# A change to a kernel

A Trainium2 kernel in raw Bass. Each change is traced through the code before it is run; then its result is given, and at the end why.

## The kernel

This version passes the check below. Parts that the changes do not touch are left out, as marked.

~~~python
from contextlib import ExitStack
import concourse.bass as bass
import numpy as np
from concourse import mybir
P = 128
BANK = 512
ALU = mybir.AluOpType
ACT = mybir.ActivationFunctionType
AX = mybir.AxisListType
F32 = mybir.dt.float32
F32R = mybir.dt.float32r
BF16 = mybir.dt.bfloat16
I32 = mybir.dt.int32
# ... lines 14 to 33 left out
):
    B, S, D = x_in.shape
    IT = w1.shape[0]
    INTER = IT * P
    RANK = c2_w.shape[0]
    DH = wo.shape[0]
    E = experts
    R = a_w.shape[2] - E
    SEG = 32
    KD = D // P
# ... lines 44 to 50 stand in the diff
    EPS = 1e-5
    QK_SCALE = float(DH) ** -0.5
    Q = P // 4
    assert D == BANK and S == BANK and DH == P and RANK <= Q and E <= Q and R * 2 == P and IT % 2 == 0
    x_rows = x_in.rearrange("b (t p) d -> b p t d", p=P)
    out_rows = out.rearrange("b (t p) d -> b p t d", p=P)
    mid = nc.dram_tensor("mid_state", (B, S, D), F32, kind="Internal").ap()
    mid_rows = mid.rearrange("b (t p) d -> b p t d", p=P)
    ctx = ExitStack()
    with ctx:
        def sem(name):
            return ctx.enter_context(nc.semaphore(name))
        class Span:
            def __init__(self, start):
                self.start = self.end = start
            def take(self, name, shape, dt=F32):
                t = nc.alloc_sbuf_tensor_at(name, shape, dt, offset=self.end)
                size = int(np.prod(shape[1:])) * mybir.dt.size(dt)
                self.end += -(-size // 32) * 32
                return t
        def raw_at(name, shape, offset):
# ... lines 72 to 83 stand in the diff
        xT_hi = both.take("xT_hi", [P, KD, S], F32R)
        xT_lo = both.take("xT_lo", [P, KD, S], F32R)
        bn = both.take("bn", [P, TT, 6])
        mean_var = both.take("mean_var", [P, TT, 2])
        rstd = both.take("rstd", [P, TT])
        bias_a = both.take("bias_a", [P, D])
        bias_b = both.take("bias_b", [P, D])
        bqkv_col = both.take("bqkv_col", [P, 3])
        comb = both.take("comb", [P, TT, 2 * Q])
# ... lines 93 to 104 left out
        c1_nat = span_c.take("c1_nat", [P, KD, RANK])
# ... lines 106 to 109 left out
        ws_hi = span_s.take("ws_hi", [P, KD, D], F32R)
        ws_raw = raw_at("ws_raw", [P, KD, D], span_s.end)
        ws_lo = span_s.take("ws_lo", [P, KD, D], F32R)
# ... lines 113 to 122 left out
        w1_raw = raw_at("w1_raw", [P, IT, KD, P], span_1l.end)
# ... lines 124 to 147 left out
        at_lo = next_2l.take("at_lo", [P, S], F32R)
        assert next_1h.end <= span_1h.end and next_1l.end <= span_1l.end
        assert next_2h.end <= span_2h.end and next_2l.end <= span_2l.end
        span_t = Span(span_2l.end)
        c2_stack = span_t.take("c2_stack", [P, INTER], F32R)
        t_stack = span_t.take("t_stack", [P, S], F32R)
        eq = span_t.take("eq", [P, BANK], BF16)
        first = span_t.take("first", [P, 2, TT, S], BF16)
# ... lines 156 to 165 stand in the diff
        qk_hi = rest_t.take("qk_hi", [P, 2, S], F32R)
        qk_lo = rest_t.take("qk_lo", [P, 2, S], F32R)
# ... lines 168 to 178 stand in the diff
        ld_c1 = sem("ld_c1")
        ld_c2 = sem("ld_c2")
        ld_mask = sem("ld_mask")
        ld_ws0 = sem("ld_ws0")
        ld_w1 = [sem(f"ld_w1_{i}") for i in range(IT)]
# ... lines 184 to 193 left out
        c2_zero = sem("c2_zero")
        c2_hi = sem("c2_hi")
        c2_split = sem("c2_split")
        ws_hi_done = sem("ws_hi_done")
        ws_split = sem("ws_split")
# ... lines 199 to 202 left out
        mask_sum = sem("mask_sum")
        mask_cnt = sem("mask_cnt")
        mask_on = sem("mask_on")
        ws0_masked = sem("ws0_masked")
# ... lines 207 to 213 stand in the diff
        xT_done = sem("xT_done")
        t_done = sem("t_done")
# ... lines 216 to 218 left out
        s0_read = sem("s0_read")
        s_biased = sem("s_biased")
        sel_done = sem("sel_done")
        seg_max = sem("seg_max")
        sel_eq = sem("sel_eq")
        sel_count = sem("sel_count")
        turns = sem("turns")
        ld_first = [sem(f"ld_first_{tt}") for tt in range(TT)]
        up_done = sem("up_done")
        relu_done = sem("relu_done")
        h_masked = sem("h_masked")
        h_hi_done = sem("h_hi_done")
        h_split = sem("h_split")
# ... lines 232 to 287 left out
        def transpose_rows(pe, g, tt, l1=False):
            pe.wait_ge(xn_ready, g * TT + tt + 1)
            for k in range(KD):
                last = nc.tensor.transpose(rows_bank(g, tt, l1)[:, k * P:(k + 1) * P],
                                           x_tile[:, tt, k * P:(k + 1) * P], ident[:])
            last.then_inc(xT_tr, 1)
        def rows_hi(act, g, tt, l1=False):
            act.wait_ge(xT_tr, g * TT + tt + 1)
            nc.scalar.activation(xT_hi[:, :, tt * P:(tt + 1) * P],
                                 rows_bank(g, tt, l1)[:].rearrange("p (k t) -> p k t", k=KD), ACT.Copy).then_inc(xT_hi_done, 1)
        def rows_lo(dve, g, tt, l1=False):
            dve.wait_ge(xT_hi_done, g * TT + tt + 1)
            cols = slice(tt * P, (tt + 1) * P)
            nc.vector.tensor_tensor(xT_lo[:, :, cols], rows_bank(g, tt, l1)[:].rearrange("p (k t) -> p k t", k=KD),
                                    xT_hi[:, :, cols].bitcast(F32), ALU.subtract).then_inc(xT_done, 1)
        def rows_stats(dve, g, tt):
# ... lines 304 to 323 stand in the diff
        def gate_sum(gp, g, tt):
            if tt == 0:
                gp.wait_ge(ld_res, g * 16 + 16)
            gp.wait_ge(s_free, g * TT + tt + 1 + TT)
            nc.gpsimd.tensor_tensor(g_tile[:, tt, :], g_tile[:, tt, :], x_res[:, tt, :], ALU.add).then_inc(rows_done, 1)
# ... lines 329 to 331 left out
        def half(i):
            return slice(i * D // 2, (i + 1) * D // 2)
# ... lines 334 to 340 stand in the diff
                last = nc.tensor.matmul(dst, a, b, start=(start and n == 0), stop=(stop and n == len(mms) - 1))
            return last
# ... lines 343 to 356 stand in the diff
        sc = [banks[4], banks[5]]
        tr = [banks[6], banks[7]]
        NROUTE = 19
# ... lines 360 to 382 stand in the diff
                sp.dma_start(bqkv_col[:], bqkv.rearrange("(j p) -> p j", p=P)).then_inc(ld_l1_small, 16)
# ... lines 384 to 389 stand in the diff
                    sp.dma_start(wqkv_raw[:], wqkv).then_inc(ld_wqkv, 16)
                    sp.dma_start(a_raw[:], a_w).then_inc(ld_wqkv, 16)
                    sp.wait_ge(s_biased, CH * TT)
                    sp.dma_start(bias_a[:], bo.rearrange("(a n) -> a n", a=1).to_broadcast([P, D])).then_inc(ld_bo, 16)
                    sp.wait_ge(up_done, (CH - 1) * IT + KD + 1)
                    sp.dma_start(base_raw[:], base_w).then_inc(ld_base, 16)
                    sp.dma_start(wo_raw[:], wo).then_inc(ld_base, 16)
                    for i in range(2):
                        part = slice(i * KE // 2, (i + 1) * KE // 2)
# ... lines 399 to 409 left out
            def chunk(c, source):
# ... lines 411 to 421 left out
                else:
                    for i in range(2):
                        sp.wait_ge(end_done, i + 1)
                        sp.dma_start(out_rows[c][:, TT - 1, half(i)], g_tile[:, TT - 1, half(i)]).then_inc(st_out, 16)
                    sp.wait_ge(st_out, CH * TT * 16 + 16)
            with sp.Fori(0, CH - 1) as c:
                chunk(c, mid_rows[c + 1])
# ... lines 429 to 444 stand in the diff
            def w2_rest(it):
                gp.wait_ge(w2_hi, it + 1)
                nc.gpsimd.tensor_tensor(w2_lo_t[:, it, :], w2_raw[:, it, :], w2_hi_t[:, it, :].bitcast(F32),
                                        ALU.subtract).then_inc(w2_lo, 1)
# ... lines 449 to 457 left out
            def head(c):
                for tt in range(TT):
                    gp.wait_ge(s0_read, c * TT + tt + 1)
                    nc.gpsimd.tensor_tensor(s_tile[:, tt, :], s_tile[:, tt, :], bias_a[:], ALU.add).then_inc(s_biased, 1)
            def next_layer():
                gp.wait_ge(t_done, CH)
                gp.memset(pick_raw[:], 0.0).then_inc(pick_ready, 1)
                for q in range(2):
                    gp.wait_ge(pick_ready, q + 1)
                    sq = pick_raw[:].rearrange("e k (h r) -> e k h r", r=R)
                    gp.affine_select(out=sq, in_=sq, compare_op=ALU.not_equal, fill=1.0, base=-q * Q,
                                     pattern=[[-EPT, KE], [-1, EPT], [0, R]], channel_multiplier=1).then_inc(pick_ready, 1)
# ... lines 470 to 490 left out
            def body(c, last):
                if last:
                    next_layer()
                rows_rstd(gp, c + 1)
                if last:
                    next_b()
                gp.wait_ge(s_biased, c * TT + TT)
                for tt in range(TT):
                    gate_product(gp, c, tt)
                for tt in range(TT):
                    gate_sum(gp, c, tt)
# ... lines 502 to 519 left out
        def _(act):
            def t_round(c):
                act.wait_ge(t_done, c + 1)
                nc.scalar.activation(t_stack[:], sels[0][:], ACT.Copy).then_inc(t_hi, 1)
            def s_read(c, tt):
                act.wait_ge(s0_done, c * TT + tt + 1)
                act.wait_ge(s_free, c * TT + tt + 1)
                nc.scalar.activation(s_tile[:, tt, :], s_bank(c, tt)[:], ACT.Copy, scale=0.5).then_inc(s0_read, 1)
# ... lines 528 to 543 stand in the diff
            def w2_round(it):
                act.wait_ge(ld_w2[it], 16)
                nc.scalar.activation(w2_hi_t[:, it, :], w2_raw[:, it, :], ACT.Copy).then_inc(w2_hi, 1)
            def next_layer(it):
                if it == 4:
                    act.wait_ge(ld_wqkv, 2 * 16)
                    nc.scalar.activation(wqkv_hi[:], wqkv_raw[:], ACT.Copy).then_inc(wqkv_hi_done, 1)
                    nc.scalar.activation(a_hi[:], a_raw[:], ACT.Copy).then_inc(wqkv_hi_done, 1)
                if it == KD + 3:
                    act.wait_ge(ld_base, 2 * 16)
                    for k in range(2):
                        nc.scalar.activation(base_hi[:, k, :], base_raw[:, k, :], ACT.Copy).then_inc(base_hi_done, 1)
                if it == KD + 4:
                    for k in range(2, KD):
                        nc.scalar.activation(base_hi[:, k, :], base_raw[:, k, :], ACT.Copy).then_inc(base_hi_done, 1)
                    nc.scalar.activation(wo_hi[:], wo_raw[:], ACT.Copy).then_inc(base_hi_done, 1)
                if it >= IT - 4:
                    i = it - (IT - 4)
# ... lines 562 to 600 stand in the diff
                    t_round(c + 1)
                act.wait_ge(down_done, c * IT + IT)
# ... lines 603 to 627 stand in the diff
                nc.scalar.activation(probs[:, tt, :], sc[tt % 2][:], ACT.Exp, bias=s_neg[:, tt:tt + 1], scale=QK_SCALE,
                                     accum_out=p_sum[:, tt:tt + 1]).then_inc(exp_done, 1)
            def prods_hi(c, kt):
                act.wait_ge(prod_done, c * KE + kt + 1)
                nc.scalar.activation(prod_hi[:, kt, :], prod[:, kt % 3, :], ACT.Copy).then_inc(prod_hi_done, 1)
# ... lines 633 to 638 left out
            def chunk(c, is_first, last):
# ... lines 640 to 681 left out
                else:
                    for i in range(2):
                        act.wait_ge(end_g, i + 1)
                        nc.scalar.activation(probs[:, TT - 1, half(i)], g_tile[:, TT - 1, half(i)], ACT.Tanh,
# ... lines 686 to 688 left out
                chunk(c, False, False)
# ... lines 690 to 727 stand in the diff
                nc.vector.tensor_tensor(part, c2_f[2 * Q:3 * Q, C2_PARTS[i]], part.bitcast(F32),
                                        ALU.subtract).then_inc(c2_split, 1)
            def t_rest(c):
                dve.wait_ge(t_hi, c + 1)
                nc.vector.tensor_tensor(t_stack[Q:2 * Q, :], sels[0][Q:2 * Q, :], t_stack[Q:2 * Q, :].bitcast(F32),
                                        ALU.subtract).then_inc(t_split, 1)
            def select(c, p, tt):
                select_largest(c, p, tt)
                select_count(c, p, tt)
            def select_largest(c, p, tt):
                n = p * TT + tt
                segs = PW[p] // SEG
                got = sels[n % 2][:, 0:PW[p]].rearrange("p (s n) -> p s n", n=SEG)
                dve.wait_ge(sel_done, c * NSEL + n + 1)
                nc.vector.reduce_max(seg_top[:, 0:segs], got, AX.X).then_inc(seg_max, 1)
                dve.wait_ge(seg_max, c * NSEL + n + 1)
                nc.vector.tensor_tensor(eq[:, 0:PW[p]].rearrange("p (s n) -> p s n", n=SEG), got,
                                        seg_top[:, 0:segs, None].to_broadcast([P, segs, SEG]),
                                        ALU.is_equal).then_inc(sel_eq, 1)
            def select_count(c, p, tt):
                n = p * TT + tt
                dve.wait_ge(sel_eq, c * NSEL + n + 1)
                turned = c * PIECES + p
                if not (isinstance(turned, int) and turned == 0):
                    dve.wait_ge(ld_first[tt], turned * 16)
                nc.vector.tensor_tensor_scan(counts[:, tt, 0:PW[p]], restart[:, 0:PW[p]], eq[:, 0:PW[p]], 0.0,
                                             ALU.mult, ALU.add).then_inc(sel_count, 1)
# ... lines 755 to 769 stand in the diff
                            rows_lo(dve, c + 1, tt)
                    if IT - 8 <= it < IT - 4:
# ... lines 772 to 788 stand in the diff
                    t_rest(c + 1)
                for tt in range(TT):
                    dve.wait_ge(tanh_done, c * TT + tt + 1)
                    nc.vector.scalar_tensor_tensor(g_tile[:, tt, :], g_tile[:, tt, :], 1.0, acc[tt][:],
# ... lines 793 to 819 stand in the diff
                steps = [0]
# ... lines 821 to 902 left out
            def chunk(c, is_first, last):
# ... lines 904 to 933 left out
                for tt in range(TT):
# ... lines 935 to 943 left out
                    if tt == 0 and not last:
                        for t in range(TT):
# ... lines 946 to 952 stand in the diff
                chunk(c, False, False)
            chunk(CH - 1, False, True)
        @block.tensor
        def _(pe):
            def rank_product():
                for k in range(KD):
                    for x in (xT_hi, xT_lo):
# ... lines 960 to 967 stand in the diff
            def select(c, p, tt):
                n = p * TT + tt
                if n == 0:
                    pe.wait_ge(t_split, c + 1)
# ... lines 972 to 982 stand in the diff
                                      for k in range(KD)]).then_inc(up_done, 1)
            def down_product(it, tts):
                pe.wait_ge(w2_lo, it + 1)
                for tt in tts:
                    last = three(acc[tt][:], [(h_hi[:, it % 2, rows(tt)], h_lo[:, it % 2, rows(tt)],
# ... lines 988 to 1009 stand in the diff
                pe.wait_ge(relu_done, c * IT + IT - 1)
                transpose_rows(pe, c + 1, 2)
                pe.wait_ge(relu_done, c * IT + IT)
                transpose_rows(pe, c + 1, 3)
                pe.wait_ge(h_split, c * IT + IT - 1)
                down_product(IT - 2, range(TT)).then_inc(down_done, 1)
                pe.wait_ge(h_split, c * IT + IT)
                down_product(IT - 1, range(0, 2))
                if not last:
# ... lines 1019 to 1043 stand in the diff
                body(c, False, False)
                head(c + 1)
            body(CH - 1, False, True)
# ... lines 1047 to 1057 left out
            def base(c, tt, k0=0, k1=KD):
# ... lines 1059 to 1062 left out
            def lora(c, tt, k0, k1):
                pe.wait_ge(prod_split, c * KE + k1)
                last = three(y[tt % 2][:], [(prod_hi[:, k, rows(tt)], prod_lo[:, k, rows(tt)], b_hi[:, k, :], b_lo[:, k, :])
# ... lines 1066 to 1184 left out
def kernel(**inputs):
    import concourse.bacc as bacc
    from concourse.bass_utils import run_bass_kernel_spmd
    x, w1, w2 = (np.asarray(inputs[n]) for n in ("L0_attn_data", "L0_ffn_w1", "L0_ffn_w2t"))
    D = x.shape[-1]
    KD, IT = D // P, w1.shape[0] // P
# ... lines 1191 to 1193 left out
    E, _, R = lora_b.shape
# ... lines 1195 to 1224 left out
~~~

## The check

Each version is built for the chip and then run in the instruction-level simulator with its race detector on. The run must end, and the outputs must be finite and agree with the reference within bounds. A version can fail by a data race, a semaphore race, a deadlock, NaN or inf, wrong values, a read of memory that it has not written, or a refusal by the build. The simulator fills memory that was never written with NaN and refuses most reads of bytes that still belong to an earlier tile.

## Change 1, to the kernel above

~~~diff
--- before.py
+++ after.py
@@ -44,7 +44,10 @@
     TT = S // P
     CH = B
     PIECES = -(-INTER // BANK)
-    PW = [min(BANK, INTER - p * BANK) for p in range(PIECES)]
+    PW = [INTER - BANK * (PIECES - 1)] + [BANK] * (PIECES - 1)
+    PO = [sum(PW[:p]) for p in range(PIECES)]
+    AT = [(p, j) for p in range(PIECES) for j in range(PW[p] // P)]
+    NEXT = [(p, tt) for p in range(1, PIECES) for tt in range(S // P)][2:]
     KE = E * R // P
     EPT = P // R
     SCALING = 32.0 / 64.0
@@ -72,12 +75,11 @@
             return nc.alloc_sbuf_tensor_at(name, shape, F32, offset=offset)
         both = Span(-(-nc.sbuf_base // 64) * 64)
         ident = both.take("ident", [P, P])
-        ident_bf = both.take("ident_bf", [P, P], BF16)
         restart = both.take("restart", [P, BANK], BF16)
         restart_e = both.take("restart_e", [P, TT * E])
         neg_half = both.take("neg_half", [P, TT])
-        eps = both.take("eps", [P, TT])
         x_tile = both.take("x_tile", [P, TT, D])
+        x_res_at = both.end
         x_res = both.take("x_res", [P, TT, D])
         s_tile = both.take("s_tile", [P, TT, D])
         g_tile = both.take("g_tile", [P, TT, D])
@@ -156,10 +158,9 @@
         counts = span_t.take("counts", [P, TT, BANK], BF16)
         seg_top = span_t.take("seg_top", [P, BANK // SEG])
         h = span_t.take("h", [P, 2, S])
-        before_h = Span(span_t.end)
         h_hi = span_t.take("h_hi", [P, 2, S], F32R)
         h_lo = span_t.take("h_lo", [P, 2, S], F32R)
-        mask_nat = before_h.take("mask_nat", [P, KD, D], I32)
+        mask_nat = nc.alloc_sbuf_tensor_at("mask_nat", [P, KD, D], I32, offset=x_res_at)
         rest_t = Span(span_2l.end)
         probs = rest_t.take("probs", [P, TT, S])
         qkv = rest_t.take("qkv", [P, 3, S])
@@ -168,11 +169,15 @@
         v_hi = rest_t.take("v_hi", [P, TT, DH], F32R)
         v_lo = rest_t.take("v_lo", [P, TT, DH], F32R)
         prod = rest_t.take("prod", [P, 3, S])
-        assert max(span_t.end, before_h.end, rest_t.end) <= nc.sbuf_usable_end
+        assert max(span_t.end, rest_t.end) <= nc.sbuf_usable_end
         banks = [ctx.enter_context(nc.psum_tensor(f"bank{i}", [P, BANK], F32)) for i in range(8)]
-        consts_gp = sem("consts_gp")
-        consts_dve = sem("consts_dve")
-        ld_x_first = sem("ld_x_first")
+        ident_in = sem("ident_in")
+        neg_half_in = sem("neg_half_in")
+        restart_in = sem("restart_in")
+        restart_e_in = sem("restart_e_in")
+        seg_in = sem("seg_in")
+        comb_in = sem("comb_in")
+        ld_x_first = [sem(f"ld_x_first_{tt}") for tt in range(TT - 1)]
         ld_x = sem("ld_x")
         ld_res = sem("ld_res")
         st_rows = sem("st_rows")
@@ -207,7 +212,8 @@
         half_bias = sem("half_bias")
         stats_in = sem("stats_in")
         stats = sem("stats")
-        rstd_step = sem("rstd_step")
+        var_eps = sem("var_eps")
+        rstd_done = sem("rstd_done")
         xn_ready = sem("xn_ready")
         xT_tr = sem("xT_tr")
         xT_hi_done = sem("xT_hi_done")
@@ -304,20 +310,38 @@
             if tt == 0:
                 dve.wait_ge(ld_x, g * 16 + 16)
             nc.vector.bn_stats(bn[:, tt, :], x_tile[:, tt, :]).then_inc(stats_in, 1)
-        def rows_moments():
+        def rows_moments(dve, g):
             for tt in range(TT):
-                last = nc.vector.bn_aggr(mean_var[:, tt, :], bn[:, tt, :])
-            last.then_inc(stats, 1)
+                nc.vector.bn_aggr(mean_var[:, tt, :], bn[:, tt, :]).then_inc(stats, 1)
+            dve.wait_ge(stats, g * TT + TT)
+            nc.vector.tensor_scalar(mean_var[:, :, 1], mean_var[:, :, 1], EPS, None, ALU.add).then_inc(var_eps, 1)
         def rows_rstd(gp, g):
-            gp.wait_ge(stats, g + 1)
-            nc.gpsimd.tensor_tensor(rstd[:], mean_var[:, :, 1], eps[:], ALU.add).then_inc(rstd_step, 1)
-            gp.wait_ge(rstd_step, g * 2 + 1)
-            nc.gpsimd.tensor_tensor(rstd[:], rstd[:], neg_half[:], ALU.pow).then_inc(rstd_step, 1)
-        def rows_norm(dve, g, tts=range(TT)):
-            dve.wait_ge(rstd_step, g * 2 + 2)
-            for tt in tts:
-                nc.vector.tensor_scalar(x_tile[:, tt, :], x_tile[:, tt, :], mean_var[:, tt, 0:1],
-                                        rstd[:, tt:tt + 1], ALU.subtract, ALU.mult).then_inc(xn_ready, 1)
+            gp.wait_ge(var_eps, TT + g)
+            nc.gpsimd.tensor_tensor(rstd[:], mean_var[:, :, 1], neg_half[:], ALU.pow).then_inc(rstd_done, 1)
+        def first_rstd(gp, tt):
+            gp.wait_ge(var_eps, tt + 1)
+            nc.gpsimd.tensor_tensor(rstd[:, tt:tt + 1], mean_var[:, tt, 1:2], neg_half[:, tt:tt + 1], ALU.pow)\
+                .then_inc(rstd_done, 1)
+        def rows_norm(dve, g):
+            dve.wait_ge(rstd_done, TT + g)
+            for tt in range(TT):
+                rows_scale(tt)
+        def rows_scale(tt):
+            nc.vector.tensor_scalar(x_tile[:, tt, :], x_tile[:, tt, :], mean_var[:, tt, 0:1],
+                                    rstd[:, tt:tt + 1], ALU.subtract, ALU.mult).then_inc(xn_ready, 1)
+        def first_rows(dve):
+            for tt in range(TT + 1):
+                if tt < TT:
+                    dve.wait_ge(ld_x if tt == TT - 1 else ld_x_first[tt], 16)
+                    nc.vector.bn_stats(bn[:, tt, :], x_tile[:, tt, :]).then_inc(stats_in, 1)
+                    dve.wait_ge(stats_in, tt + 1)
+                    nc.vector.bn_aggr(mean_var[:, tt, :], bn[:, tt, :]).then_inc(stats, 1)
+                    dve.wait_ge(stats, tt + 1)
+                    nc.vector.tensor_scalar(mean_var[:, tt, 1:2], mean_var[:, tt, 1:2], EPS, None, ALU.add)\
+                        .then_inc(var_eps, 1)
+                if tt:
+                    dve.wait_ge(rstd_done, tt)
+                    rows_scale(tt - 1)
         def gate_product(gp, g, tt):
             gp.wait_ge(silu_done, g * TT + tt + 1)
             nc.gpsimd.tensor_tensor(g_tile[:, tt, :], g_tile[:, tt, :], s_tile[:, tt, :], ALU.mult).then_inc(s_free, 1)
@@ -334,7 +358,7 @@
         def rows(tt):
             return slice(tt * P, (tt + 1) * P)
         def s_bank(c, tt):
-            return acc[tt] if isinstance(c, int) and c == 0 else up[tt % 2]
+            return up[1 - tt % 2] if isinstance(c, int) and c == 0 else up[tt % 2]
         def three(dst, pairs, start=True, stop=True):
             mms = [(a, b) for ah, al, bh, bl in pairs for a, b in ((ah, bh), (ah, bl), (al, bh))]
             for n, (a, b) in enumerate(mms):
@@ -343,14 +367,18 @@
         seg_ones = g_tile[:, 0, 0:P]
         row_cnt = g_tile[:, 0, P:2 * P]
         on = g_tile[:, 0, 2 * P:3 * P]
-        c2_f = first[:].bitcast(F32).rearrange("p a t n -> p (a t n)")[:, 0:INTER]
-        C2_PARTS = [slice(0, BANK), slice(BANK, INTER)]
+        c2_f = s_tile[:].rearrange("p t d -> p (t d)")[:, 0:INTER]
+        C2_PARTS = [slice(0, PW[0]), slice(PW[0], INTER)]
         up = [banks[0], banks[1]]
         acc = [banks[2 + tt] for tt in range(TT)]
         sels = [banks[6], banks[7]]
-        mask_bank = banks[5]
+        warm_bank = banks[5]
         NSEL = PIECES * TT
         MB = D // SEG
+        WARM = 14
+        WS_AT = (5, 6)
+        MASK_N = TT * NEXT[WS_AT[0] - 1][0] + NEXT[WS_AT[0] - 1][1]
+        S_AT = (9, 11)
         logits = qkv[R:R + E, 2, :]
         pj = [banks[0], banks[1]]
         y = [banks[2], banks[3]]
@@ -360,23 +388,21 @@
         block = ctx.enter_context(nc.Block())
         @block.sync
         def _(sp):
-            for q in range(2):
-                sp.dma_start(x_tile[:, 2 * q:2 * q + 2, :], x_rows[0][:, 2 * q:2 * q + 2, :])\
-                    .then_inc(ld_x if q else ld_x_first, 16)
-                if q == 0:
-                    sp.dma_start(c1_nat[:], c1_w).then_inc(ld_c1, 16)
-            sp.dma_start(mask_nat[:], mask).then_inc(ld_mask, 16)
+            for tt in range(TT):
+                sp.dma_start(x_tile[:, tt, :], x_rows[0][:, tt, :]).then_inc(ld_x if tt == TT - 1 else ld_x_first[tt], 16)
+            sp.dma_start(c1_nat[:], c1_w).then_inc(ld_c1, 16)
+            for it in range(2):
+                sp.dma_start(w1_raw[:, it], w1[it]).then_inc(ld_w1[it], 16)
             sp.wait_ge(c2_zero, 1)
             for q in range(4):
                 sp.dma_start(c2_f[q * Q:q * Q + RANK, :], c2_w).then_inc(ld_c2, 16)
-            sp.dma_start(w1_raw[:, 0], w1[0]).then_inc(ld_w1[0], 16)
-            sp.dma_start(ws_raw[:], w_s0).then_inc(ld_ws0, 16)
-            sp.dma_start(w1_raw[:, 1], w1[1]).then_inc(ld_w1[1], 16)
             for it in range(2, IT + 2):
                 if it < IT:
                     sp.dma_start(w1_raw[:, it], w1[it]).then_inc(ld_w1[it], 16)
                 sp.dma_start(w2_raw[:, it - 2], w2[it - 2]).then_inc(ld_w2[it - 2], 16)
                 if it == 4:
+                    sp.dma_start(mask_nat[:], mask).then_inc(ld_mask, 16)
+                    sp.dma_start(ws_raw[:], w_s0).then_inc(ld_ws0, 16)
                     sp.dma_start(bias_a[:], b_s0.rearrange("(a n) -> a n", a=1).to_broadcast([P, D])).then_inc(ld_bias, 16)
             sp.dma_start(bias_b[:], base_b.rearrange("(a n) -> a n", a=1).to_broadcast([P, D])).then_inc(ld_l1_small, 16)
             with nc.allow_non_contiguous_dma(reason="three short columns"):
@@ -384,6 +410,7 @@
             def chunk(c, source, last):
                 sp.wait_ge(xT_tr, c * TT + TT)
                 sp.dma_start(x_tile[:], source).then_inc(ld_x, 16)
+                sp.wait_ge(mask_sum, 1)
                 sp.dma_start(x_res[:], x_rows[c]).then_inc(ld_res, 16)
                 if last:
                     sp.wait_ge(s0_done, CH * TT)
@@ -429,16 +456,25 @@
             chunk(CH - 1, None)
         @block.gpsimd
         def _(gp):
-            gp.memset(ident[:], 0.0).then_inc(consts_gp, 1)
-            gp.memset(ident_bf[:], 0.0).then_inc(consts_gp, 1)
-            gp.memset(neg_half[:], -0.5).then_inc(consts_gp, 1)
-            gp.memset(eps[:], EPS).then_inc(consts_gp, 1)
-            gp.wait_ge(consts_gp, 4)
-            for m in (ident, ident_bf):
-                gp.affine_select(out=m[:], in_=m[:], compare_op=ALU.not_equal, fill=1.0, base=0,
-                                 pattern=[[-1, P]], channel_multiplier=1).then_inc(consts_gp, 1)
+            gp.memset(ident[:], 0.0).then_inc(ident_in, 1)
+            gp.wait_ge(ident_in, 1)
+            gp.affine_select(out=ident[:], in_=ident[:], compare_op=ALU.not_equal, fill=1.0, base=0,
+                             pattern=[[-1, P]], channel_multiplier=1).then_inc(ident_in, 1)
+            gp.memset(neg_half[:], -0.5).then_inc(neg_half_in, 1)
+            gp.memset(c2_f, 0.0).then_inc(c2_zero, 1)
+            gp.wait_ge(neg_half_in, 1)
+            first_rstd(gp, 0)
+            gp.memset(seg_ones, 0.0).then_inc(seg_in, 1)
+            gp.memset(restart_e[:], 2.0).then_inc(restart_e_in, 1)
+            gp.memset(comb[:], 0.0).then_inc(comb_in, 1)
+            gp.wait_ge(seg_in, 1)
+            for q in range(4):
+                gp.memset(g_tile[q * Q:(q + 1) * Q, 0, q * Q:(q + 1) * Q], 1.0).then_inc(seg_in, 1)
+            gp.wait_ge(restart_e_in, 1)
+            gp.memset(restart_e[:].rearrange("p (s n) -> p s n", n=E)[:, :, 0:1], 0.0).then_inc(restart_e_in, 1)
             gp.sem_inc(s_free, TT)
-            rows_rstd(gp, 0)
+            for tt in range(1, TT):
+                first_rstd(gp, tt)
             def w1_rest(it):
                 gp.wait_ge(w1_hi, it + 1)
                 nc.gpsimd.tensor_tensor(w1_lo_t[:, it], w1_raw[:, it], w1_hi_t[:, it].bitcast(F32), ALU.subtract).then_inc(w1_lo, 1)
@@ -528,16 +564,27 @@
             def turn_counts(c, p, tt):
                 act.wait_ge(sel_count, c * NSEL + p * TT + tt + 1)
                 if p >= 2:
-                    act.wait_ge(h_masked, c * IT + 4 * (p - 1))
+                    act.wait_ge(h_masked, c * IT + PO[p - 1] // P)
                 elif not (isinstance(c, int) and c == 0):
                     act.wait_ge(h_masked, c * IT)
                 act.sem_inc(turns, 1)
                 act.dma_start_transpose(first[:, p % 2, 0:PW[p] // P, rows(tt)], counts[:, tt, 0:PW[p]])\
                     .then_inc(ld_first[tt], 16)
             def head(c):
-                for tt in range(TT):
+                for tt in range(2):
                     s_read(c, tt)
-                    turn_counts(c, 0, tt)
+                    turn_counts(c, 0, 2 * tt)
+                    turn_counts(c, 0, 2 * tt + 1)
+                for tt in range(2, TT):
+                    s_read(c, tt)
+                turn_counts(c, 1, 0)
+                turn_counts(c, 1, 1)
+                relu(c, 0)
+            def relu(c, it):
+                act.wait_ge(up_done, c * IT + it + 1)
+                if it >= 2:
+                    act.wait_ge(h_split, c * IT + it - 1)
+                nc.scalar.activation(h[:, it % 2, :], up[it % 2][:], ACT.Relu).then_inc(relu_done, 1)
             def w1_round(it):
                 act.wait_ge(ld_w1[it], 16)
                 nc.scalar.activation(w1_hi_t[:, it], w1_raw[:, it], ACT.Copy).then_inc(w1_hi, 1)
@@ -562,39 +609,23 @@
                     act.wait_ge(ld_b[i // 2], 16)
                     for k in range(2 * i, 2 * i + 2):
                         nc.scalar.activation(b_hi[:, k, :], b_raw[:, k, :], ACT.Copy).then_inc(b_hi_done, 1)
-            def body(c, first, last):
+            def body(c, begun, last):
                 for it in range(IT):
-                    act.wait_ge(up_done, c * IT + it + 1)
-                    if it >= 2:
-                        act.wait_ge(h_split, c * IT + it - 1)
-                    nc.scalar.activation(h[:, it % 2, :], up[it % 2][:], ACT.Relu).then_inc(relu_done, 1)
-                    if it == 1:
-                        turn_counts(c, 1, 0)
-                    if first:
-                        if it == 0:
-                            for k in range(KD):
-                                act.wait_ge(ws0_masked, k + 1)
-                                nc.scalar.activation(ws_hi[:, k, :], ws_raw[:, k, :], ACT.Copy).then_inc(ws_hi_done, 1)
-                            w1_round(2)
-                            w2_round(0)
-                            w1_round(3)
-                            w2_round(1)
-                            head(c)
-                        if it + 4 < IT:
-                            w1_round(it + 4)
-                        if it + 2 < IT:
-                            w2_round(it + 2)
-                    if last:
-                        next_layer(it)
                     if it == IT - 1:
                         for tt in range(2):
                             rows_hi(act, c + 1, tt)
+                    elif it + 1 >= begun:
+                        relu(c, it + 1)
+                    if last:
+                        next_layer(it)
                     act.wait_ge(h_masked, c * IT + it + 1)
                     if it >= 2:
                         act.wait_ge(down_done, c * IT + it - 1)
                     nc.scalar.activation(h_hi[:, it % 2, :], h[:, it % 2, :], ACT.Copy).then_inc(h_hi_done, 1)
-                    if 0 < it < 4 * (PIECES - 1):
-                        turn_counts(c, it // 4 + 1, it % 4)
+                    if begun == 2:
+                        first_chunk(it)
+                    elif it < len(NEXT):
+                        turn_counts(c, *NEXT[it])
                 for tt in range(2, TT):
                     rows_hi(act, c + 1, tt)
                 if not last:
@@ -603,25 +634,57 @@
                 act.wait_ge(g_free, c + 1)
                 for tt in range(TT):
                     nc.scalar.activation(g_tile[:, tt, :], acc[tt][:], ACT.Tanh, scale=0.5).then_inc(tanh_done, 1)
+            def first_chunk(it):
+                if it < 2:
+                    turn_counts(0, 1, 2 * it)
+                    w1_round(it + 4)
+                    w2_round(it + 1)
+                    turn_counts(0, 1, 2 * it + 1)
+                    return
+                if it < len(NEXT):
+                    turn_counts(0, *NEXT[it])
+                if it + 4 < IT:
+                    w1_round(it + 4)
+                if it + 1 < IT:
+                    w2_round(it + 1)
+                if it in WS_AT:
+                    for k in range(2):
+                        k += 2 * (it - WS_AT[0])
+                        act.wait_ge(ws0_masked, k + 1)
+                        nc.scalar.activation(ws_hi[:, k, :], ws_raw[:, k, :], ACT.Copy).then_inc(ws_hi_done, 1)
+                if it + 2 in S_AT:
+                    for tt in range(2):
+                        s_read(0, 2 * S_AT.index(it + 2) + tt)
             act.wait_ge(ld_c1, 16)
             act.wait_ge(c1_zero, 1)
             for q in range(4):
                 last_hi = nc.scalar.activation(c1_stack[:, :, q * Q:q * Q + RANK], c1_nat[:], ACT.Copy)
             last_hi.then_inc(c1_hi, 1)
-            for tt in range(TT):
-                rows_hi(act, 0, tt)
+            rows_hi(act, 0, 0)
+            rows_hi(act, 0, 1)
             w1_round(0)
+            rows_hi(act, 0, 2)
+            rows_hi(act, 0, 3)
+            w1_round(1)
             act.wait_ge(ld_c2, 4 * 16)
             nc.scalar.activation(c2_stack[:, C2_PARTS[0]], c2_f[:, C2_PARTS[0]], ACT.Copy).then_inc(c2_hi, 1)
             t_round(0)
-            w1_round(1)
+            w1_round(2)
             nc.scalar.activation(c2_stack[:, C2_PARTS[1]], c2_f[:, C2_PARTS[1]], ACT.Copy).then_inc(c2_hi, 1)
-            body(0, True, False)
+            relu(0, 0)
+            turn_counts(0, 0, 0)
+            turn_counts(0, 0, 1)
+            w1_round(3)
+            relu(0, 1)
+            turn_counts(0, 0, 2)
+            turn_counts(0, 0, 3)
+            w2_round(0)
+            body(0, 2, False)
             head(1)
             with act.Fori(1, CH - 1) as c:
-                body(c, False, False)
+                body(c, 1, False)
                 head(c + 1)
-            body(CH - 1, False, True)
+            body(CH - 1, 1, True)
             def probs_exp(c, tt):
                 act.wait_ge(neg_max, c * TT + tt + 1)
                 act.wait_ge(silu_done, (c + CH - 1) * TT + tt + 1)
@@ -690,38 +753,40 @@
             chunk(CH - 1, False, True)
         @block.vector
         def _(dve):
-            nc.vector.memset(restart[:], 2.0).then_inc(consts_dve, 1)
-            nc.vector.memset(restart_e[:], 2.0).then_inc(consts_dve, 1)
-            nc.vector.memset(c2_f, 0.0).then_inc(c2_zero, 1)
             nc.vector.memset(c1_stack[:].bitcast(F32), 0.0).then_inc(c1_zero, 1)
-            nc.vector.memset(seg_ones, 0.0).then_inc(consts_dve, 1)
-            nc.vector.memset(comb[:], 0.0).then_inc(consts_dve, 1)
-            dve.wait_ge(consts_dve, 4)
-            nc.vector.memset(restart[:].rearrange("p (s n) -> p s n", n=SEG)[:, :, 0:1], 0.0).then_inc(consts_dve, 1)
-            nc.vector.memset(restart_e[:].rearrange("p (s n) -> p s n", n=E)[:, :, 0:1], 0.0).then_inc(consts_dve, 1)
-            for q in range(4):
-                nc.vector.memset(g_tile[q * Q:(q + 1) * Q, 0, q * Q:(q + 1) * Q], 1.0).then_inc(consts_dve, 1)
+            nc.vector.memset(restart[:], 2.0).then_inc(restart_in, 1)
+            dve.wait_ge(restart_in, 1)
+            nc.vector.memset(restart[:].rearrange("p (s n) -> p s n", n=SEG)[:, :, 0:1], 0.0).then_inc(restart_in, 1)
             dve.sem_inc(y_read, TT)
             dve.sem_inc(o_read, TT)
+            first_rows(dve)
             dve.wait_ge(c1_hi, 1)
             lo_rows = c1_stack[:, :, 3 * Q:3 * Q + RANK]
             nc.vector.tensor_tensor(lo_rows, c1_nat[:], lo_rows.bitcast(F32), ALU.subtract).then_inc(c1_split, 1)
-            dve.wait_ge(ld_x_first, 16)
-            for tt in range(2):
-                nc.vector.bn_stats(bn[:, tt, :], x_tile[:, tt, :]).then_inc(stats_in, 1)
-            dve.wait_ge(ld_x, 16)
-            for tt in range(2, TT):
-                nc.vector.bn_stats(bn[:, tt, :], x_tile[:, tt, :]).then_inc(stats_in, 1)
-            dve.wait_ge(stats_in, TT)
-            rows_moments()
-            rows_norm(dve, 0)
             for tt in range(TT):
                 rows_lo(dve, 0, tt)
-            dve.wait_ge(ld_mask, 16)
-            dve.wait_ge(consts_dve, 10)
-            with nc.allow_low_precision(reason="counts of ones"):
-                nc.vector.reduce_sum(row_cnt[:, 0:KD * MB].rearrange("p (k n) -> p k n", k=KD),
-                                     mask_nat[:].rearrange("p k (n s) -> p k n s", s=SEG), AX.X).then_inc(mask_sum, 1)
+            def mask_counts():
+                dve.wait_ge(ld_mask, 16)
+                dve.wait_ge(seg_in, 5)
+                with nc.allow_low_precision(reason="counts of ones"):
+                    nc.vector.reduce_sum(row_cnt[:, 0:KD * MB].rearrange("p (k n) -> p k n", k=KD),
+                                         mask_nat[:].rearrange("p k (n s) -> p k n s", s=SEG), AX.X).then_inc(mask_sum, 1)
+            def mask_switch():
+                dve.wait_ge(mask_cnt, 1)
+                nc.vector.tensor_scalar(on[:, 0:KD * MB], sels[MASK_N % 2][:, 0:KD * MB], 0.0, None, ALU.is_gt)\
+                    .then_inc(mask_on, 1)
+            def mask_ws(ks):
+                dve.wait_ge(mask_on, 1)
+                dve.wait_ge(ld_ws0, 16)
+                for k in ks:
+                    part = ws_raw[:, k, :].rearrange("p (n s) -> p n s", s=SEG)
+                    nc.vector.tensor_tensor(part, part, on[:, k * MB:(k + 1) * MB][:, :, None].to_broadcast([P, MB, SEG]),
+                                            ALU.mult).then_inc(ws0_masked, 1)
+            def ws_rest(ks):
+                for k in ks:
+                    dve.wait_ge(ws_hi_done, k + 1)
+                    nc.vector.tensor_tensor(ws_lo[:, k, :], ws_raw[:, k, :], ws_hi[:, k, :].bitcast(F32),
+                                            ALU.subtract).then_inc(ws_split, 1)
             def c2_rest(i):
                 dve.wait_ge(c2_hi, i + 1)
                 part = c2_stack[2 * Q:3 * Q, C2_PARTS[i]]
@@ -755,15 +820,17 @@
             def head(c):
                 for tt in range(TT):
                     select(c, 0, tt)
-            def body(c, last):
+                for tt in range(2):
+                    select(c, 1, tt)
+            def body(c, opening, last):
                 for it in range(IT):
-                    if 0 < it < 4 * (PIECES - 1):
-                        select(c, it // 4 + 1, it % 4)
+                    todo = [(1, 2 * it), (1, 2 * it + 1)] if opening and it < 2 else NEXT[it:it + 1]
                     dve.wait_ge(relu_done, c * IT + it + 1)
-                    if it % 4 == 0:
+                    p, j = AT[it]
+                    if j == 0:
                         for tt in range(TT):
-                            dve.wait_ge(ld_first[tt], (c * PIECES + it // 4 + 1) * 16)
-                    nc.vector.scalar_tensor_tensor(h[:, it % 2, :], first[:, it // 4 % 2, it % 4, :], 1.0, h[:, it % 2, :],
+                            dve.wait_ge(ld_first[tt], (c * PIECES + p + 1) * 16)
+                    nc.vector.scalar_tensor_tensor(h[:, it % 2, :], first[:, p % 2, j, :], 1.0, h[:, it % 2, :],
                                                    ALU.is_equal, ALU.mult).then_inc(h_masked, 1)
                     if it == IT - 1:
                         for tt in range(2):
@@ -772,17 +839,30 @@
                         rows_stats(dve, c + 1, it - (IT - 8))
                     if it == IT - 4:
                         dve.wait_ge(stats_in, (c + 1) * TT + TT)
-                    if it == 0:
-                        select_largest(c, 1, 0)
+                    if opening and it == WS_AT[0] - 1:
+                        mask_switch()
+                    if todo:
+                        select_largest(c, *todo[0])
                     dve.wait_ge(h_hi_done, c * IT + it + 1)
                     nc.vector.tensor_tensor(h_lo[:, it % 2, :], h[:, it % 2, :], h_hi[:, it % 2, :].bitcast(F32),
                                             ALU.subtract).then_inc(h_split, 1)
-                    if it == 0:
-                        select_count(c, 1, 0)
+                    if todo:
+                        select_count(c, *todo[0])
+                    if todo[1:]:
+                        select(c, *todo[1])
                     if it == IT - 4:
-                        rows_moments()
+                        rows_moments(dve, c + 1)
                     if it == IT - 2:
                         rows_norm(dve, c + 1)
+                    if opening:
+                        if it == WS_AT[0] - 2:
+                            mask_counts()
+                        if it == WS_AT[0] - 1:
+                            mask_ws(range(0, 2))
+                        if it == WS_AT[0]:
+                            mask_ws(range(2, 4))
+                        if it in (WS_AT[0] + 1, WS_AT[0] + 2):
+                            ws_rest(range(2 * (it - WS_AT[0] - 1), 2 * (it - WS_AT[0] - 1) + 2))
                 for tt in range(2, TT):
                     rows_lo(dve, c + 1, tt)
                 if not last:
@@ -793,27 +873,15 @@
                                                    ALU.add, ALU.mult).then_inc(silu_done, 1)
             c2_rest(0)
             t_rest(0)
-            dve.wait_ge(mask_cnt, 1)
-            nc.vector.tensor_scalar(on[:, 0:KD * MB], mask_bank[:, 0:KD * MB], 0.0, None, ALU.is_gt).then_inc(mask_on, 1)
-            dve.wait_ge(mask_on, 1)
-            dve.wait_ge(ld_ws0, 16)
-            for k in range(KD):
-                part = ws_raw[:, k, :].rearrange("p (n s) -> p n s", s=SEG)
-                nc.vector.tensor_tensor(part, part, on[:, k * MB:(k + 1) * MB][:, :, None].to_broadcast([P, MB, SEG]),
-                                        ALU.mult).then_inc(ws0_masked, 1)
+            for tt in range(TT):
+                select(0, 0, tt)
             c2_rest(1)
-            for k in range(KD):
-                dve.wait_ge(ws_hi_done, k + 1)
-                nc.vector.tensor_tensor(ws_lo[:, k, :], ws_raw[:, k, :], ws_hi[:, k, :].bitcast(F32),
-                                        ALU.subtract).then_inc(ws_split, 1)
-            dve.wait_ge(c2_split, 2)
-            head(0)
-            body(0, False)
+            body(0, True, False)
             head(1)
             with dve.Fori(1, CH - 1) as c:
-                body(c, False)
+                body(c, False, False)
                 head(c + 1)
-            body(CH - 1, True)
+            body(CH - 1, False, True)
             def wide(a):
                 return a[:, :, None].to_broadcast([P, TT, E])
             def route(c):
@@ -946,7 +1014,7 @@
                             rows_stats(dve, c + CH + 1, t)
                         dve.wait_ge(stats_in, (c + CH + 1) * TT + TT)
                     if tt == 1 and not last:
-                        rows_moments()
+                        rows_moments(dve, c + CH + 1)
                         rows_norm(dve, c + CH + 1)
             chunk(0, True, False)
             with dve.Fori(1, CH - 1) as c:
@@ -960,8 +1028,11 @@
                         last = nc.tensor.matmul(sels[0][:], c1_stack[:, k, :], x[:, k, :], start=(k == 0 and x is xT_hi),
                                                 stop=(k == KD - 1 and x is xT_lo))
                 last.then_inc(t_done, 1)
-            def s_product(c, tt, early=False):
-                if not early and tt >= 2:
+            def s_product(c, tt):
+                if isinstance(c, int) and c == 0:
+                    pe.wait_ge(ws_split, KD)
+                    pe.wait_ge(relu_done, S_AT[tt // 2] - 1 + tt % 2)
+                elif tt >= 2:
                     pe.wait_ge(s0_read, c * TT + tt - 1)
                 three(s_bank(c, tt)[:], [(xT_hi[:, k, rows(tt)], xT_lo[:, k, rows(tt)], ws_hi[:, k, :], ws_lo[:, k, :])
                                       for k in range(KD)]).then_inc(s0_done, 1)
@@ -972,11 +1043,11 @@
                 elif n >= 2:
                     pe.wait_ge(sel_eq, c * NSEL + n - 1)
                 nc.tensor.matmul(sels[n % 2][:, 0:PW[p]], t_stack[:, rows(tt)],
-                                 c2_stack[:, p * BANK:p * BANK + PW[p]], start=True, stop=True).then_inc(sel_done, 1)
-            def up_product(c, it, early=False):
+                                 c2_stack[:, PO[p]:PO[p] + PW[p]], start=True, stop=True).then_inc(sel_done, 1)
+            def up_product(c, it):
                 if it >= 2:
                     pe.wait_ge(relu_done, c * IT + it - 1)
-                elif not early:
+                elif not (isinstance(c, int) and c == 0):
                     pe.wait_ge(s0_read, c * TT + TT - 1 + it)
                 pe.wait_ge(w1_lo, it + 1)
                 three(up[it % 2][:], [(w1_hi_t[:, it, k, :], w1_lo_t[:, it, k, :], xT_hi[:, k, :], xT_lo[:, k, :])
@@ -988,22 +1059,53 @@
                                                w2_hi_t[:, it, :], w2_lo_t[:, it, :])], start=(it == 0), stop=(it == IT - 1))
                 return last
             def head(c):
-                for tt in range(TT):
-                    select(c, 0, tt)
-                    s_product(c, tt)
+                select(c, 0, 0)
+                select(c, 0, 1)
+                s_product(c, 0)
+                select(c, 0, 2)
+                select(c, 0, 3)
+                s_product(c, 1)
+                select(c, 1, 0)
+                select(c, 1, 1)
+                s_product(c, 2)
+                s_product(c, 3)
+                up_product(c, 0)
+            def first_chunk(it):
+                if it == 1:
+                    select(0, 0, 2)
+                    select(0, 0, 3)
+                elif it < 4:
+                    if it == 2:
+                        pe.wait_ge(c2_split, 2)
+                    select(0, 1, 2 * (it - 2))
+                    select(0, 1, 2 * (it - 2) + 1)
+                elif it <= len(NEXT):
+                    if it - 1 == WS_AT[0] - 1:
+                        pe.wait_ge(mask_sum, 1)
+                        pe.wait_ge(sel_eq, MASK_N - 1)
+                        nc.tensor.matmul(sels[MASK_N % 2][:, 0:KD * MB], seg_ones, row_cnt[:, 0:KD * MB],
+                                         start=True, stop=True).then_inc(mask_cnt, 1)
+                        pe.wait_ge(mask_on, 1)
+                    select(0, *NEXT[it - 1])
             def body(c, first, last):
-                if not first:
-                    up_product(c, 0)
                 for it in range(1, IT):
-                    if not (first and it == 1):
-                        up_product(c, it)
-                    if (it - 1) // 4 + 1 < PIECES:
-                        select(c, (it - 1) // 4 + 1, (it - 1) % 4)
+                    if first and it in S_AT:
+                        s_product(0, 2 * S_AT.index(it))
+                        s_product(0, 2 * S_AT.index(it) + 1)
+                    if first and it - 1 in S_AT:
+                        pe.wait_ge(s0_read, 2 * S_AT.index(it - 1) + 2)
+                    elif first and it in S_AT:
+                        pe.wait_ge(s0_read, 2 * S_AT.index(it) + 1)
+                    up_product(c, it)
+                    if first:
+                        first_chunk(it)
+                    elif it <= len(NEXT):
+                        select(c, *NEXT[it - 1])
                     if it >= 2:
                         pe.wait_ge(h_split, c * IT + it - 1)
-                        if first and it == 2:
-                            pe.wait_ge(s0_read, TT)
                         down_product(it - 2, range(TT)).then_inc(down_done, 1)
+                        if first and it == 3:
+                            select(0, *NEXT[2])
                 pe.wait_ge(sel_eq, c * NSEL + NSEL)
                 for tt in range(2):
                     transpose_rows(pe, c + 1, tt)
@@ -1019,25 +1121,19 @@
                     pe.wait_ge(xT_done, (c + 1) * TT + TT)
                     rank_product()
                 down_product(IT - 1, range(2, TT)).then_inc(down_done, 1)
-            pe.wait_ge(consts_gp, 6)
+            pe.wait_ge(restart_in, 2)
+            for _ in range(WARM):
+                nc.tensor.matmul(warm_bank[:], restart[:, 0:P], restart[:], start=True, stop=True)
+            pe.wait_ge(ident_in, 2)
             for tt in range(TT):
                 transpose_rows(pe, 0, tt)
             pe.wait_ge(c1_split, 1)
             pe.wait_ge(xT_done, TT)
             rank_product()
-            pe.wait_ge(mask_sum, 1)
-            nc.tensor.matmul(mask_bank[:, 0:KD * MB], seg_ones, row_cnt[:, 0:KD * MB],
-                             start=True, stop=True).then_inc(mask_cnt, 1)
-            up_product(0, 0, True)
+            up_product(0, 0)
             pe.wait_ge(c2_split, 1)
             select(0, 0, 0)
-            up_product(0, 1, True)
-            pe.wait_ge(ws_split, KD)
-            for tt in range(TT):
-                s_product(0, tt, True)
-                if tt < TT - 1:
-                    select(0, 0, tt + 1)
-            pe.wait_ge(c2_split, 2)
+            select(0, 0, 1)
             body(0, True, False)
             head(1)
             with pe.Fori(1, CH - 1) as c:
~~~

### Trace

1. Hunks in order.
- Shapes: `PW` puts the short piece first; new `PO`, `AT`, `NEXT`.
- SBUF: `ident_bf`, `eps` go; `mask_nat` moves onto `x_res`; `before_h` goes.
- Semaphores: `consts_*` split into six; `ld_x_first` per tile; `rstd_step` becomes `var_eps`, `rstd_done`.
- Row statistics: `stats` counts per tile; new `first_rows`, `first_rstd`.
- `s_bank` for c=0 becomes `up[1 - tt % 2]`; `c2_f` moves onto `s_tile`; `warm_bank`, `WS_AT`, `MASK_N`, `S_AT`.
- SP: load order; `mask_sum` wait before the `x_res` load.
- GpSimd: takes most memsets.
- ACT, DVE, PE: `relu` runs one ahead; selects follow `NEXT`; mask, `ws` and `s_product` work moves into body(0); warm-up matmuls.

2. Sizes. TT=4, KD=4, MB=16. `c2_f` needs INTER ≤ 2048. `NEXT[WS_AT[0] - 1]` needs five entries: PIECES=2 gives 2, PIECES=3 gives 6, PIECES=4 gives 10. `S_AT` reaches 11 and `s_product` comes in `range(1, IT)`, so IT ≥ 12, and IT is even. The old short last piece points to IT=14: PIECES=4, PW=[256,512,512,512], PO=[0,256,768,1280], NSEL=16. The input shape is left out; IT=14 is the working value. NEXT holds n=6..15, so `MASK_N`=4·2+2=10 and the mask bank is `sels[0]`.

3. Statistics counts. `first_rows` leaves `stats`=4, `var_eps`=4, `rstd_done`=4. For g=1: `stats >= 8`, `var_eps >= 5`, `rstd_done >= 5`, each the next value. Does the old `bn_aggr`→reader order survive? `dve.wait_ge(stats, g * TT + TT)` precedes the EPS add. The rewrite of `mean_var` for g=1 follows `rows_scale` of g=0, whose completion reaches DVE through `xn_ready`→`xT_tr`→`xT_hi_done` in `rows_lo`. `ld_x` gets 16 from tile 3 only, so `g * 16 + 16` still holds.

4. `c2_f` on `s_tile`. The GpSimd memset signals `c2_zero`, SP waits, ACT waits `ld_c2 >= 64`. The first overwrite is `s_read(0, 0)` in ACT `first_chunk(7)`, behind `h_masked >= 8`, which DVE raises after `c2_rest(1)` has been consumed (`c2_split >= 2` on PE → `sel_done` → DVE). `mask_nat` on `x_res` is read by `mask_counts`, and `sp.wait_ge(mask_sum, 1)` holds the `x_res` load back. `mask_counts` waits `seg_in >= 5` before writing `row_cnt` inside `seg_ones`' row; columns P..P+64 lie outside the memset's 0:P.

5. PE select order in chunk 0. Prologue: n=0,1. `first_chunk(1)`: n=2,3. it=2: n=4,5. it=3: n=6,7, then `select(0, *NEXT[2])`, n=8, after `down_product(1)`. it=4: NEXT[3], n=9. it=5: mask matmul, then n=10. it=6..10: n=11..15. DVE: n=0..3 before the body, it=0: 4,5; it=1: 6,7; it=2: 8, and so on to it=9: 15. ACT turns 0..3, then 4,5 / 6,7 / 8.. alike. All three give 16.

6. Can the n=8 select deadlock? It waits `sel_eq >= 7`, from DVE it=1 before `h_hi_done >= 2`; PE has already waited `h_split >= 2`, which lies later on DVE. DVE it=2 needs `relu_done >= 3` (ACT it=1: `up_done >= 3`, `h_split >= 1`) and `ld_first >= 32` for p=1, since AT[2]=(1,0); turns 4..7 come in ACT `first_chunk(0)` and `(1)`, needing `sel_count` 5..8, i.e. PE it=2,3. PE `up_product(3)` needs `relu_done >= 2` and `w1_lo >= 4`, with `w1_round(3)` in the prologue. The chain advances; the GpSimd interleave of `w1_rest` and `w2_rest` is left out.

7. Mask bank. The matmul into `sels[0]` waits `sel_eq >= MASK_N - 1` = 9, the last read of n=8. `mask_counts` runs at the end of DVE it=3, `mask_switch` in it=4 before `select_largest` n=10, and PE waits `mask_on >= 1` before writing n=10. DVE it=4 needs `relu_done >= 5`, so `up_done >= 5` from PE it=4, earlier. `ws0_masked` 1,2 come at DVE it=4, 3,4 at it=5; ACT rounds at it=5,6; `ws_rest` at DVE it=6,7; PE needs `ws_split >= 4` at it=9, having waited only `h_split >= 7` before. No cycle.

8. `s_product` in the `up` banks. At PE it=9: tt=0 writes `up[1]` after `relu_done >= 8` (relu 7, bank 1); tt=1 writes `up[0]` after `relu_done >= 9` (relu 8). `up_product(9)` into `up[1]` waits `s0_read >= 1`; `up_product(10)` waits `s0_read >= 2`. ACT issues relu 8 at it=7 and both `s_read` in `first_chunk(7)`, after `h_masked >= 8` and `down_done >= 6`; `down_product(5)` is PE it=7. At it=11: `relu_done >= 10`, `>= 11`, `s0_read >= 3`, then 4 at it=12; ACT it=9 matches. Both banks are guarded.

9. Weight rounds on ACT. w1: 0..3, 4, 5, then `it + 4` for it=2..9 gives 6..13. w2: 0, 1, 2, then 3..13. `down_product(it-2)` needs `w2_round(it-2)` from `first_chunk(it-3)`, which precedes it. Counts complete.

10. `first` double buffer. Piece p≥2 overwrites the slot of p−2 after `h_masked >= PO[p-1] // P`: p=2 gives 2, p=3 gives 6, the ends of pieces 0 and 1. For p=0,1 of chunk c the wait is `c * IT`. DVE needs p=2 at it=6, turned by ACT it=5 (NEXT[5], n=11); p=3 at it=10, turned at it=9. Rewrites of `counts` wait `ld_first[tt] >= turned * 16`. With `first` no longer under `c2_f`, every slot read (p=0, j<2) is written by the transpose.

11. `head(1)`. PE n=0..3 wait `t_split`, `sel_eq`; n=4 waits `sel_eq >= 16+3`. ACT: `s_read` 0, turns 0,1, `s_read` 1, turns 2,3. DVE select n=4 waits `ld_first[0] >= 80`, the turn of p=0 in this head. `s_product(1, 2)` waits `s0_read >= 5`, `up_product(1, 0)` waits `>= 7`, `up_product(1, 1)` waits `>= 8`. `s_product(1,0)` into `up[0]` follows PE's waits on `relu_done` and `h_split >= IT`. The `s_read` waits on `s_free` come from GpSimd gate products, independent of this head.

12. Last iteration on ACT. relu IT−1 is issued at it=IT−2; `rows_hi` at IT−1 needs `xT_tr`, after PE's `sel_eq >= NSEL`, reached at DVE it=9. xT overwrite for chunk 1 follows those transposes, issued after all `up_product` and `s_product` matmuls, which the Trainium skill (TensorE: Matmul & The Clock Gate) says complete in program order. `rows_bank` is left out, so its overlap with `up`, `sels` or `warm_bank` cannot be read.

13. Removed waits. `dve.wait_ge(consts_dve, 10)` covered `restart`, `restart_e`, `comb`. `restart`: PE waits `restart_in >= 2`, and DVE's scan is downstream of PE. `restart_e_in` and `comb_in` are incremented, yet no hunk waits on `comb_in` or on `restart_e_in >= 2`. Is the layer-1 read on DVE ordered? GpSimd's `rstd_done` increments come later in its queue; the Trainium skill (GPSIMD Engine Reference) gives per-core order only, and each core keeps its own partitions, so a later 128-partition instruction completes after those memsets. DVE waits `rstd_done >= 2`, which gives the order. `seg_ones` for PE is covered by `seg_in`→`mask_sum`. Warm matmuls use bf16 SBUF operands, N=512, one bank.

14. Weighing. No certain fault appears in the printed lines. The weakest points are the unawaited `comb_in`/`restart_e_in` and the omitted GpSimd order. The riskiest new access is `s_product` into `up[1 - tt % 2]`, closed by `pe.wait_ge(relu_done, S_AT[tt // 2] - 1 + tt % 2)` and the `s0_read` waits. The version is expected to pass.

Verdict before the run: it passes the check (chance of passing: 62 in 100).

### Result

The version failed with a data race.

~~~text
RaceCondition: Serialization hazard (Pool instruction with Q7 core 2 writing SBUF partitions 32-47 then Pool instruction with Q7 core 0 writing SBUF partitions 32-47): the earlier instruction is Pool instruction #13 and engine Pool is only synchronized with Pool instructions through #11 when the current instruction issues; two Q7 cores both reading, or both writing, the same 16 SBUF partitions at the same time can corrupt data and hang the Pool engine (seen on trn2 hardware). Make the Pool engine wait for the earlier instruction's completion before it issues the current one.
Earlier instruction:
I-345 :  PL Memset out=[dt.float32@comb_65_set:[[256, 128], [1, 256]]] mode=Const constant=0  update:S[comb_in]++1
Current instruction:
I-348 :  PL Memset out=[dt.float32@g_tile_56_set+65568:[[2048, 32], [1, 32]]] mode=Const constant=1065353216  update:S[seg_in]++1
~~~

## Trying a fix

Pool #13, `gp.memset(comb[:], 0.0)`, starts at partition 0, so Q7 core 2 writes partitions 32-47. The current memset is the q=1 block of `g_tile`. Its operand starts at partition 32, so core 0 writes the same partitions. Pool is synchronized only through #11, which matches `gp.wait_ge(seg_in, 1)` on the `seg_ones` memset; `restart_e` and `comb` follow it unawaited. The change set this off by moving the four block memsets from DVE to Pool. The reverse slip follows: the 128-partition memset of `restart_e` columns comes after the blocks for q=1, 2 and 3 with no wait on them. A repair must await both full memsets before the blocks, and all blocks before the next full instruction. Waits on the existing semaphores keep the work on Pool.

~~~diff
--- before.py
+++ after.py
@@ -469,7 +469,9 @@
             gp.memset(comb[:], 0.0).then_inc(comb_in, 1)
             gp.wait_ge(seg_in, 1)
+            gp.wait_ge(restart_e_in, 1)
+            gp.wait_ge(comb_in, 1)
             for q in range(4):
                 gp.memset(g_tile[q * Q:(q + 1) * Q, 0, q * Q:(q + 1) * Q], 1.0).then_inc(seg_in, 1)
-            gp.wait_ge(restart_e_in, 1)
+            gp.wait_ge(seg_in, 5)
             gp.memset(restart_e[:].rearrange("p (s n) -> p s n", n=E)[:, :, 0:1], 0.0).then_inc(restart_e_in, 1)
             gp.sem_inc(s_free, TT)
~~~

All three full memsets finish before a block shifts the core numbering, and `seg_in >= 5` closes the blocks before `restart_e` and `first_rstd` run on 128 partitions. The four blocks share no partitions. Every awaited increment comes from an earlier Pool instruction: one for `comb_in`, one for `restart_e_in`, and one plus four for `seg_in`. No cycle or space cost arises. The remaining risk is a hidden second fault in the reordered first chunk or in left-out Pool code. Chance of passing: 80 in 100.

The patched version passed the check.

The patch cures the fault: the patched version passed, though it was not run on a chip. It gives up the overlap of the blocks with both full memsets, even for q=0. No run tested `gp.wait_ge(seg_in, 5)` alone, so that part is not proven. "A repair must await both full memsets" is too strong: issuing the blocks from VectorE, as before the change, would mend it too.

## Why change 1 failed

The deciding rule comes from the message: two Q7 cores must not both write, or both read, the same 16 SBUF partitions at once. Here the two writes go to different tensors. The Trainium skill (GPSIMD Engine Reference) agrees that consecutive Pool instructions are no barrier between cores. Before the change these memsets ran on VectorE, so no Q7 core wrote them.

On the chip, the message reports corruption and hangs seen on trn2. This kernel was not run on a chip.

The trace in hindsight. No step visited the GpSimd neighbours of the four quadrant memsets. Step 1 noted "GpSimd: takes most memsets", and steps 4 and 13 checked those memsets only against other engines. Step 13 assumed "each core keeps its own partitions" and applied it only to 128-partition instructions. By the message it is false for an instruction that starts at partition 32.

The cited page's warning that Pool order is no barrier called for a look at those neighbours. Step 14's "No certain fault appears in the printed lines" was therefore wrong: both instructions that the message names stand in the printed GpSimd hunk.

The trace's other suspicion was that nothing waits on `comb_in` or on `restart_e_in >= 2`. No printed line makes another engine wait on either count. In the patched version Pool itself awaits `comb_in` before it issues `first_rstd(gp, 1)`, whose `rstd_done` increment DVE awaits, so `comb` is ordered. For the second memset of `restart_e` the order still rests on step 13's argument, which concerns only instructions that start at partition 0. The semaphore counts of steps 3 to 11 recount correctly for the assumed IT=14.

To carry over. When instructions move to GpSimd, note the start partition and partition count of each. Where two Pool instructions would put different Q7 cores on the same 16 SBUF partitions, and both write there or both read there, check that a completion wait separates the two, even if they touch different tensors and other Pool instructions stand between them.
